# A change to a kernel

A Trainium2 kernel in raw Bass. Each change is traced through the code before it is run; then its result is given, and at the end why.

## The inputs

From the reference program:

~~~python
kernel_name = 'mk_flamingo_gated_d1_seqx_r4_aa39e7'
~~~

The reference program's inputs, by name, type and shape:

~~~text
x: float32 [4, 512, 256]
ctx_1024: float32 [4, 512, 256]
g_xattn: float32 [1]
g_ffn: float32 [1]
L0_ffn_router_w: float32 [8, 256]
L0_ffn_rg: float32 [8, 256, 1024]
L0_ffn_ru: float32 [8, 256, 1024]
L0_ffn_rd: float32 [8, 1024, 256]
L0_ffn_sg: float32 [256, 2048]
L0_ffn_su: float32 [256, 2048]
L0_ffn_sd: float32 [2048, 256]
~~~

## The kernel

This version passes the check below. Parts that the changes do not touch are left out, as marked.

~~~python
from contextlib import ExitStack
import concourse.bass as bass
from concourse import mybir
ALU = mybir.AluOpType
ACT = mybir.ActivationFunctionType
F32 = mybir.dt.float32
F16 = mybir.dt.float16
I32 = mybir.dt.int32
AX_X = mybir.AxisListType.X
P = 128
BIG = 1e30
BIG_ROW = 1000.0
LN_EPS = 1e-5
RMS_EPS = 1.1920928955078125e-07
CAPACITY_FACTOR = 1.25
Y_SCALE = 64.0
W_SCALE = 256.0
A_SCALE = 16.0
LAG = 2
WARM_UP = 32
def flamingo_dtw_moe(nc, x, folded, g_xattn, g_ffn, router_w, rg, ru, rd, sg, su, sd, out, stop=None):
    B, SEQ, H = x.shape
    E, _, IR = rg.shape
    IS = sg.shape[1]
    T = B * SEQ
    W = T // P
    NJ = P // B
    KC = H // P
    NI = SEQ // P
    HALF = SEQ // 2
    NP = NJ // 2
    BW = SEQ // NP
    CW = BW + 1
    SKEW = 2
    S = HALF + SKEW * (NP - 1)
    ROWS = [32, 32, 64, 64, 64]
    RC = max(ROWS)
    NC = len(ROWS)
    ROW_0 = [sum(ROWS[:m]) for m in range(NC)]
    PER_BANK = [P * 2 // n for n in ROWS]
    PARTS = [(m, q) for m in range(NC) for q in range(BW // PER_BANK[m])]
    PARTS_TO = [sum(m <= c for m, _ in PARTS) for c in range(NC)]
    WQ = 4
    NW = BW // WQ
    CAP = int(CAPACITY_FACTOR * T / E)
    NG = 4
    WG = W // NG
    GT = WG * P
    NO_SLOT = 4 * E * CAP
    IC, IC_E = IS // P, IR // P
    TILES_E = [(m, min(P, CAP - m)) for m in range(0, CAP, P)]
    EX_STORES = 16 * 3
    ORDER = [1, 2, 0, 3]
    JOBS = [("shared", g) for g in ORDER[:2]] + [("expert", e) for e in range(E)] + [("shared", g) for g in ORDER[2:]]
    CHUNKS = [(n, kind, i, c) for n, (kind, i) in enumerate(JOBS) for c in range(IC if kind == "shared" else IC_E)]
    NCH = len(CHUNKS)
    FIRST_CHUNK = [next(q for q, ch in enumerate(CHUNKS) if ch[0] == n) for n in range(len(JOBS))] + [NCH]
    PIECE = 1024
    PIECES = 3 * KC * IR // PIECE
    split_at = {}
    for e in range(E):
# ... lines 62 to 65 left out
    LATE_TURN = 2
    ROUTER_FROM = 4
    BASE_AT = ROUTER_FROM + 5
    router_stages = {ROUTER_FROM: (0,), ROUTER_FROM + 1: (1,), ROUTER_FROM + 2: (2,), ROUTER_FROM + 3: (3, 4),
                     BASE_AT: (5,), BASE_AT + 1: (6, 7), BASE_AT + 2: (8,)}
    OUT_SCALE = 1.0 / (A_SCALE * W_SCALE)
    assert [n for _, n in TILES_E] == [P, P, P // 2]
    assert NJ == 32 and H == 2 * P and SEQ == 4 * P and W == 16
    with ExitStack() as stack:
        def sb(name, shape, dt=F32):
            return stack.enter_context(nc.sbuf_tensor(name, shape, dt))
        def sem(name):
            return stack.enter_context(nc.semaphore(name))
        bank = [stack.enter_context(nc.psum_tensor(f"bank{i}", [P, 512], F32)) for i in range(8)]
        X = sb("x_rows", [P, W, H])
        region_a = sb("region_a", [P, 3 * KC * T])
        region_c = sb("region_c", [P, W * H])
        region_d = sb("region_d", [P, BW * (S + 2) // 2])
        region_e = sb("region_e", [P, (S + 2) * CW])
        region_f = sb("region_f", [P, (S + 1) * CW])
# ... lines 86 to 92 left out
        table = region_e[:, :].rearrange("p (s c) -> p s c", c=CW)
        cost = region_f[:, :].rearrange("p (s c) -> p s c", c=CW)
        halves = BW * S // 2
        is_left = region_d[:, 0:halves].bitcast(F16).rearrange("p (w s) -> p w s", w=BW)
        no_up = region_e[:, 0:halves].bitcast(F16).rearrange("p (w s) -> p w s", w=BW)
        leave = region_f[:, 0:halves].bitcast(F16).rearrange("p (w s) -> p w s", w=BW)
        leave_b = region_f[:, halves:2 * halves].bitcast(F16).rearrange("p (w s) -> p w s", w=BW)
        entered = region_e[:, halves:halves + BW * HALF // 2].bitcast(F16).rearrange("p (w i) -> p w i", w=BW)
        left = region_e[:, 0:BW * HALF // 2].bitcast(F16).rearrange("p (w i) -> p w i", w=BW)
        pathT = region_d[:, 0:W * SEQ // 2].bitcast(F16).rearrange("p (n w b j) -> p n w b j", n=NI, w=W, b=B)
# ... lines 103 to 117 left out
        slots = nc.dram_tensor("slots", (E * CAP, 2 * H), F16).ap()
        ex_rows = nc.dram_tensor("ex_rows", (E * CAP, H), F32).ap()
        exT = sb("exT", [P, 2, 2 * KC, CAP], F16)
# ... lines 121 to 145 left out
        ctx_norm = sb("ctx_norm", [P, HALF])
        raw = sb("raw", [P, 2, PIECE])
        picked = raw[:, 0, :].rearrange("p (r d n) -> p r d n", r=2, d=2)
        end_pick = raw[:, 1, 0:NP * BW].rearrange("p (s w) -> p s w", w=BW)
        ends = raw[:, 1, NP * BW:NP * BW + 8 * CW].rearrange("p (n w) -> p n w", w=CW)
        ln_norm = sb("ln_norm", [P, 2, W])
        lane_norm = sb("lane_norm", [P, BW])
        sq_dump = sb("sq_dump", [P, 2, H])
# ... lines 154 to 168 left out
        at_pos = sb("at_pos", [P, NP])
# ... lines 170 to 197 left out
        min_done = sem("min_done")
        scan_done = sem("scan_done")
# ... lines 200 to 219 left out
        prod_ready = sem("prod_ready")
        picked_done = sem("picked_done")
        summed = sem("summed")
        clamped = sem("clamped")
        skewed = [sem(f"skewed{m}") for m in range(NC)]
        raw_loaded = [sem(f"raw_loaded{i}") for i in range(2)]
        masks_done = sem("masks_done")
        offers_done = sem("offers_done")
        offers_ready = sem("offers_ready")
        forced_done = sem("forced_done")
        leave_parts = sem("leave_parts")
        leave_done = sem("leave_done")
        on_path_done = sem("on_path_done")
        raw_hi_done = sem("raw_hi_done")
        raw_scaled = sem("raw_scaled")
        raw_lo_done = sem("raw_lo_done")
        router_loaded = sem("router_loaded")
        zeros_set = sem("zeros_set")
        slots_zeroed = sem("slots_zeroed")
# ... lines 239 to 278 left out
            def __init__(self, semaphore):
                self.semaphore, self.n = semaphore, 0
            def link(self, eng, instruction):
                self.n += 1
                instruction.then_inc(self.semaphore, 1)
                eng.wait_ge(self.semaphore, self.n)
            def mark(self, instruction):
                self.n += 1
                instruction.then_inc(self.semaphore, 1)
                return self.n
        def store_expert(sp, e):
            full = sum(n == P for _, n in TILES_E)
            r = e * CAP
            sp.wait_ge(ex_out_moved, 2 * (e + 1))
            sp.dma_start(ex_rows[r:r + full * P, :].rearrange("(m p) h -> p m h", p=P),
                         ex_out[:, e % 2, 0:full, :]).then_inc(ex_stored, 16)
            m, n = TILES_E[full]
            for c in range(2):
                sp.dma_start(ex_rows[r + m:r + m + n, c * P:(c + 1) * P],
                             ex_out[c * n:(c + 1) * n, e % 2, full, 0:P]).then_inc(ex_stored, 16)
        def raw_piece(n):
            m, r = divmod(n, 4)
            if m == 2:
                return sd[4 * r * P:4 * (r + 1) * P, :].rearrange("(i p) h -> p i h", p=P)
            k, half = divmod(r, 2)
            return (sg, su)[m][k * P:(k + 1) * P, half * PIECE:(half + 1) * PIECE]
        def split_piece(n, z):
            m, r = divmod(n, 4)
            if m == 2:
                return down16[:, z, 4 * r:4 * (r + 1), :].rearrange("p i h -> p (i h)")
            k, half = divmod(r, 2)
            return gu16[:, m, z, k, half * PIECE:(half + 1) * PIECE]
        def group_of_bank(n):
            g, c = divmod(n, 2)
            return NW - 1 - g, c
        PAIRS = [g * WG // 2 + c for g in ORDER for c in range(WG // 2)]
        GROUPS_FOR = [NW - 1] * (W // 4) + [NW] * (W // 4)
        def half(t, h):
            return t.rearrange("p (g w) -> p g w", g=NG)[:, slice(1, 3) if h == 0 else slice(0, NG, NG - 1), :]
        @block.sync
        def _(sp):
            sp.dma_start(X[:, :, :], x.rearrange("b (l w) h -> (b l) w h", w=W)).then_inc(x_loaded, 16)
            sp.dma_start(ctx_rows, folded.rearrange("b d (c p) h -> p (b d c) h", p=P)).then_inc(ctx_loaded, 16)
            for n, g in enumerate((g_xattn, g_ffn)):
                sp.dma_start(gates[:, n:n + 1], g.partition_broadcast(P)).then_inc(small_loaded, 16)
            for k in range(KC):
                sp.dma_start(rw[:, k, :], router_w[:, k * P:(k + 1) * P].rearrange("e p -> p e"),
                             allow_slow_non_contiguous=True).then_inc(router_loaded, 16)
            for m in range(NC):
                sp.wait_ge(dist_done, PARTS_TO[m])
                if m == 0:
                    sp.wait_ge(pads_set, 3)
                    sp.wait_ge(border_set, 1)
                for j in range(NP):
                    r = 2 + ROW_0[m] + SKEW * j
                    sp.dma_start(table[j:P:NP, r:r + ROWS[m], :], dist[j:P:NP, m % 2, 0:ROWS[m], :]).then_inc(skewed[m], 16)
            sp.wait_ge(dist_done, len(PARTS))
            for n in range(12):
                if n >= 2:
                    sp.wait_ge(raw_lo_done, n - 1)
                sp.dma_start(raw[:, n % 2, :] if n < 8 else raw[:, n % 2, :].rearrange("p (i h) -> p i h", h=H),
                             raw_piece(n)).then_inc(raw_loaded[n % 2], 16)
            sp.wait_ge(zeros_set, 1)
            for n in range(E * CAP // P):
                sp.dma_start(slots[n * P:(n + 1) * P, :], end_pick[:, :, :].rearrange(
                    "p s w -> p (s w)")[:, 0:H].bitcast(F16)).then_inc(slots_zeroed, 16)
            def load_expert(u):
                e, m = divmod(u, 3)
                src = (rg[e], ru[e], rd[e])[m].rearrange("(k p) i -> p k i", p=P)
                sp.dma_start(ex_raw[u % 2].rearrange("p (k i) -> p k i", k=src.shape[1]), src).then_inc(ex_raw_loaded[u % 2], 16)
            sp.wait_ge(pathT_ready, 2 * NW)
            load_expert(0)
            sp.wait_ge(x2_done, W // 2)
            load_expert(1)
            tiles_full = sum(n == P for _, n in TILES_E)
            sp.wait_ge(ex_lo_done, KC)
            load_expert(2)
            sp.wait_ge(scattered, 16 * 2 * W)
            for e in range(E):
                if e:
                    sp.wait_ge(exT_ready, 2 * e)
                r = e * CAP
                sp.dma_start(ex_in[:, 0:tiles_full, :, :], slots[r:r + tiles_full * P, :].rearrange(
                    "(m p) (z h) -> p m z h", p=P, z=2)).then_inc(ex_in_loaded, 16)
                for m, n in TILES_E[tiles_full:]:
                    sp.dma_start(ex_in[0:n, m // P, :, :], slots[r + m:r + m + n, :].rearrange(
                        "p (z h) -> p z h", z=2)).then_inc(ex_in_loaded, 16)
                for u in range(max(3 * e + 2, 3), min(3 * e + 5, 3 * E)):
                    sp.wait_ge(ex_lo_done, (u - 1) * KC)
                    load_expert(u)
                if e:
                    store_expert(sp, e - 1)
            store_expert(sp, E - 1)
            outs = out.rearrange("b (l w) h -> (b l) w h", w=W)
            for k, g in enumerate(ORDER):
                sp.wait_ge(shared_added, 2 * (k + 1))
                sp.wait_ge(routed_added, 2 * WG * (k + 1))
                sp.dma_start(outs[:, g * WG:(g + 1) * WG, :], X[:, g * WG:(g + 1) * WG, :]).then_inc(stored, 16)
            sp.wait_ge(stored, 16 * NG)
        @block.gpsimd
        def _(pool):
            pool.memset(ident[:, :], 0.0).then_inc(consts, 1)
            pool.memset(ident16[:, :], 0.0).then_inc(consts, 1)
            pool.memset(ones[:, :], 1.0).then_inc(consts, 1)
            pool.memset(ln_eps[:, :], LN_EPS).then_inc(consts, 1)
# ... lines 384 to 386 left out
            pool.wait_ge(consts, 6)
            pool.tensor_scalar(iota_less[:, :], iota[:, :], 0.5, None, ALU.subtract).then_inc(consts, 1)
            for m in (ident, ident16):
                pool.affine_select(out=m[:, :], in_=m[:, :], compare_op=ALU.not_equal, fill=1.0,
# ... lines 391 to 402 left out
            pool.wait_ge(lane_norm_ready, 1)
            pool.memset(region_e[:, 0:(SKEW * (NP - 1) + 2) * CW], 0.0).then_inc(pads_set, 1)
            pool.memset(region_e[:, (HALF + 2) * CW:(S + 2) * CW], 0.0).then_inc(pads_set, 1)
            pool.wait_ge(pads_set, 2)
            pool.memset(table[:, 0, 0:1], BIG).then_inc(pads_set, 1)
            pool.wait_ge(norm_ready, 1)
            pool.memset(cost[:, 0, 1:CW], BIG).then_inc(top_set, 1)
            pool.wait_ge(lane_norm_done, 1)
            pool.wait_ge(ctx_norm_done, 2)
            n_sum = 0
            for n, (m, q) in enumerate(PARTS):
                V, R = PER_BANK[m], ROWS[m]
# ... lines 415 to 421 left out
                        pool.wait_ge(summed, n_sum)
                    pool.tensor_tensor(total, total, part, ALU.add).then_inc(summed, 1)
                    n_sum += 1
            for n in range(12):
                pool.wait_ge(raw_scaled, n + 1)
                pool.tensor_tensor(split_piece(n, 1), raw[:, n % 2, :], split_piece(n, 0), ALU.subtract).then_inc(raw_lo_done, 1)
            pool.memset(earlier[:, :], 1.0).then_inc(consts, 1)
            pool.memset(rms_eps[:, :], RMS_EPS).then_inc(consts, 1)
            pool.memset(goes_on[:, :, :], 1.0).then_inc(consts, 1)
# ... lines 431 to 435 left out
            pool.memset(goes_on[:, :, 0:1], 0.0).then_inc(consts, 1)
            pool.affine_select(out=earlier[:, :], in_=earlier[:, :], compare_op=ALU.is_gt, fill=0.0,
                               base=0, pattern=[[1, P]], channel_multiplier=-1).then_inc(consts, 1)
            pool.wait_ge(masks_done, 2)
            for w in range(BW):
                pool.tensor_tensor(leave[:, w, :], is_left[:, w, :], iota[:, :], ALU.mult).then_inc(leave_parts, 1)
                pool.tensor_tensor(leave_b[:, w, :], no_up[:, w, :], iota_less[:, :], ALU.mult).then_inc(leave_parts, 1)
            pool.wait_ge(leave_done, 1)
            pool.memset(end_pick[:, :, :], 0.0).then_inc(zeros_set, 1)
            for b in range(B):
                pool.wait_ge(ctx_hi_done, b + 1)
                s = slice(b * NI, (b + 1) * NI)
                pool.tensor_tensor(ctx16[:, 1, s, :], ctx_rows[:, s, :], ctx16[:, 0, s, :],
                                   ALU.subtract).then_inc(ctx_lo_done, 1)
            pool.wait_ge(slots_zeroed, 16 * (E * CAP // P))
            pool.wait_ge(y_lo_done, NG)
            pool.wait_ge(y_hi_done, NG)
            pool.wait_ge(to_slot_done, 1)
# ... lines 454 to 468 left out
        def _(act):
            def move_yT(n):
                act.wait_ge(yT_ready, 2 * n + 1)
                act.activation(yT[:, ORDER[n], 0, :, :], bank[6][:, :].bitcast(F16).rearrange("p (k n) -> p k n", k=KC),
                               ACT.Copy).then_inc(yT_moved_act, 1)
            def move_pathT(g):
                for n in (2 * g, 2 * g + 1):
                    q, c = group_of_bank(n)
                    f, v = divmod(WQ * q, W)
                    src = bank[n % 4][:, :].rearrange("p (w b l) -> p w b l", w=WQ, b=B)
                    act.wait_ge(pathT_ready, n + 1)
                    act.activation(pathT[:, c, v:v + WQ, :, f:NJ:2], src[:, :, :, 0:NP], ACT.Copy).then_inc(pathT_moved, 1)
                    act.activation(pathT[:, 2 + c, W - WQ - v:W - v, :, 1 - f:NJ:2], src[:, ::-1, :, NJ - 1:NP - 1:-1],
                                   ACT.Copy).then_inc(pathT_moved, 1)
            def move_ctxT(n):
                b, k = divmod(n, KC)
                act.wait_ge(ctxT_ready, n + 1)
                act.activation(ctxT[:, k, b * SEQ:(b + 1) * SEQ], bank[n % 4][:, :], ACT.Copy).then_inc(ctxT_moved, 1)
            act.wait_ge(consts, 4)
            act.wait_ge(bn_done, 1)
# ... lines 489 to 491 left out
            for n in range(KC * W // 4):
                q, k = divmod(n, KC)
                act.wait_ge(lnT_ready, n + 1)
                for f in range(2):
                    w = W * f + 4 * q
                    act.activation(lnT[:, k, w:w + 4, :, 0:NP],
                                   bank[4 + n % 4][:, :].rearrange("p (w b j f) -> p f w b j", w=4, b=B, f=2)[:, f],
                                   ACT.Copy, scale=-2.0).then_inc(lnT_moved_act, 1)
            act.wait_ge(ln1_done, W)
            for w in range(W):
# ... lines 502 to 506 left out
            for n in range(len(PARTS) + 1):
                if n < len(PARTS):
                    V = PER_BANK[PARTS[n][0]]
                    act.wait_ge(prod_ready, n + 1)
                    if n >= 2:
                        act.wait_ge(clamped, n - 1)
                        act.wait_ge(dist_done, n - 1)
                    for d, mine in enumerate((chain0, chain1)):
                        act.activation(picked[:, n % 2, d, :].rearrange("p (w i) -> p w i", w=V),
                                       bank[1 + n % 3][:, :].rearrange("p (w d i) -> p d w i", w=V, d=2)[:, d],
                                       ACT.Copy, scale=mine).then_inc(picked_done, 1)
                if n:
                    r = n - 1
                    m, q = PARTS[r]
                    V = PER_BANK[m]
# ... lines 522 to 525 left out
                        act.wait_ge(skewed[m - 2], 16 * NP)
                    act.activation(dist[:, m % 2, 0:ROWS[m], 1 + V * q:1 + V * (q + 1)].rearrange("p i w -> p w i"),
                                   picked[:, r % 2, 0, :].rearrange("p (w i) -> p w i", w=V), ACT.Sqrt).then_inc(dist_done, 1)
            for n in range(12):
                act.wait_ge(raw_loaded[n % 2], 16 * (n // 2 + 1))
                act.activation(split_piece(n, 0), raw[:, n % 2, :], ACT.Copy, scale=W_SCALE).then_inc(raw_hi_done, 1)
                act.activation(raw[:, n % 2, :], raw[:, n % 2, :], ACT.Copy, scale=W_SCALE).then_inc(raw_scaled, 1)
            act.wait_ge(router_loaded, 16 * KC)
            act.activation(rw16[:, 0, :, :], rw[:, :, :], ACT.Copy, scale=W_SCALE).then_inc(rw_hi_done, 1)
            act.wait_ge(small_loaded, 32)
            act.activation(tanhs[:, :], gates[:, :], ACT.Tanh).then_inc(tanh_done, 1)
            act.wait_ge(leave_done, 1)
            for b in range(B):
                s = slice(b * NI, (b + 1) * NI)
                act.activation(ctx16[:, 0, s, :], ctx_rows[:, s, :], ACT.Copy).then_inc(ctx_hi_done, 1)
            for g in range(NW):
                move_pathT(g)
            for h in range(2):
                if h:
                    for n in range(2):
                        move_yT(n)
                act.wait_ge(bn2_done, h + 1)
                act.activation(half(rstd[:, 0, :], h), half(mv[:, :, 1], h), ACT.Sqrt, bias=ln_eps[:, 0:1]).then_inc(std2_done, 1)
                for n in (2 * h, 2 * h + 1):
                    s = slice(ORDER[n] * WG, (ORDER[n] + 1) * WG)
                    act.wait_ge(yn_done, (n + 1) * WG)
                    act.activation(y16[:, s, 0, :], yn[:, s, :], ACT.Copy).then_inc(y_hi_done, 1)
            act.wait_ge(msq_done, 1)
            act.activation(msq[:, 1, :], msq[:, 0, :], ACT.Sqrt, scale=1.0 / Y_SCALE ** 2, bias=rms_eps[:, 0:1]).then_inc(rms_done, 1)
            for q in range(NCH + 1):
                if q < NCH:
# ... lines 557 to 561 left out
                    act.activation(gated[q % 2][:, 0:cols], bank[q % 2][:, 0:cols], ACT.Silu,
                                   scale=1.0 / (Y_SCALE * W_SCALE)).then_inc(silu_done, 1)
                if q >= 1:
                    r = q - 1
                    cols = GT if CHUNKS[r][1] == "shared" else CAP
                    act.wait_ge(gated_done, q)
                    if r >= 4:
                        act.wait_ge(down_done, r - 3)
                    act.activation(act16[:, r % 4, 0, 0:cols], act32[r % 2][:, 0:cols], ACT.Copy).then_inc(act_hi_done, 1)
                if q == LATE_TURN:
                    for n in range(2, NG):
                        move_yT(n)
                if q == ROUTER_FROM:
                    act.wait_ge(shifted, 1)
                    act.activation(probs[:, :, :], probs[:, :, :], ACT.Exp).then_inc(exp_done, 1)
                for e, j in split_at.get(q, ()):
# ... lines 578 to 584 left out
                    act.activation(ex_gu[e % 2][:, 0, j * PIECE:(j + 1) * PIECE],
                                   ex_raw[m % 2][:, k * PIECE:(k + 1) * PIECE], ACT.Copy,
                                   scale=W_SCALE).then_inc(ex_hi_done, 1)
                if q in turn_at:
                    e = turn_at[q]
                    act.wait_ge(exT_ready, 2 * e + 1)
                    act.activation(exT[:, e % 2, 0:KC, :], bank[6][:, :].bitcast(F16)[:, 0:KC * CAP].rearrange(
                        "p (k n) -> p k n", k=KC), ACT.Copy).then_inc(exT_moved_act, 1)
                job = next((n for n in range(len(JOBS)) if FIRST_CHUNK[n + 1] + LAG - 1 == q), None)
                if job is not None and JOBS[job][0] == "expert":
# ... lines 595 to 598 left out
                    act.activation(ex_out[:, e % 2, 0:2, :], bank[4][:, :].rearrange("p (m h) -> p m h", m=2),
                                   ACT.Copy).then_inc(ex_out_moved, 1)
                    act.activation(ex_out[:, e % 2, 2, 0:P], bank[5][:, 0:P], ACT.Copy).then_inc(ex_out_moved, 1)
        @block.vector
        def _(dve):
            step = Count(dve_step)
            def link(instruction):
                step.link(dve, instruction)
# ... lines 607 to 623 left out
            nc.vector.tensor_scalar(dist[:, :, :, 0].rearrange("p m i -> p (m i)"), iota[:, 0:2 * RC], 0.0, border,
                                    ALU.is_ge, ALU.mult).then_inc(border_set, 1)
            dve.wait_ge(x_loaded, 16)
            for w in range(W):
# ... lines 628 to 635 left out
            for w in range(W):
                nc.vector.tensor_scalar(ln1[:, w, :], X[:, w, :], mv[:, w, 0:1], rstd[:, 1, w:w + 1],
                                        ALU.subtract, ALU.mult).then_inc(ln1_done, 1)
            link(nc.vector.memset(spread, 0.0))
            for f in range(2):
# ... lines 641 to 656 left out
            dve.wait_ge(norm_ready, 1)
            nc.vector.tensor_scalar(ctx_norm[:, :], bank[0][:, 0:HALF], chain0, None, ALU.mult).then_inc(ctx_norm_done, 1)
            dve.wait_ge(ctx_norm_done, 1)
            nc.vector.scalar_tensor_tensor(out=ctx_norm[:, :], in0=bank[0][:, HALF:SEQ], scalar=chain1,
                                           in1=ctx_norm[:, :], op0=ALU.mult, op1=ALU.add).then_inc(ctx_norm_done, 1)
            dve.wait_ge(lane_norm_ready, 1)
            nc.vector.tensor_copy(lane_norm[:, :], bank[4][:, 0:BW]).then_inc(lane_norm_done, 1)
            link(nc.vector.tensor_scalar(cost[:, 0, 0:1], border, -1.0, BIG, ALU.mult, ALU.add))
            dve.wait_ge(top_set, 1)
            to_next = [l - (l % NP > 0) for l in range(NJ)]
            for s in range(S):
                if s in ROW_0:
                    dve.wait_ge(skewed[ROW_0.index(s)], 16 * NP)
                if s:
                    dve.wait_ge(scan_done, s)
                nc.vector.tensor_tensor(table[:, s, 1:CW], cost[:, s, 1:CW], cost[:, s, 0:BW],
                                        ALU.min).then_inc(min_done, 1)
                dve.wait_ge(min_done, s + 1)
                if s:
                    dve.wait_ge(shift_done, s)
                nc.vector.tensor_tensor_scan(out=cost[:, s + 1, :], data0=table[:, s, :], data1=table[:, s + 2, :],
                                             initial=BIG, op0=ALU.min, op1=ALU.add).then_inc(scan_done, 1)
                nc.vector.stream_shuffle(table[:, s + 1, 0:1], cost[:, s, BW:CW], to_next).then_inc(shift_done, 1)
            dve.wait_ge(scan_done, S)
            dve.wait_ge(shift_done, S)
            dve.wait_ge(skewed[NC - 1], 16 * NP)
            at_left = cost[:, 1:S + 1, 0:BW].rearrange("p s w -> p w s")
            at_diag = cost[:, 0:S, 0:BW].rearrange("p s w -> p w s")
            at_up = cost[:, 0:S, 1:CW].rearrange("p s w -> p w s")
            least = table[:, 0:S, 1:CW].rearrange("p s w -> p w s")
            nc.vector.tensor_tensor(is_left, at_left, least, ALU.is_lt).then_inc(masks_done, 1)
            dve.wait_ge(raw_lo_done, 12)
            link(nc.vector.tensor_tensor(end_pick[:, :, :], cost[:, HALF:HALF + SKEW * (NP - 1) + 1:SKEW, 1:CW],
                                         at_pos[:, :].unsqueeze(2).broadcast_to((P, NP, BW)), ALU.mult))
            dve.wait_ge(masks_done, 1)
            nc.vector.tensor_tensor(no_up, at_up, at_diag, ALU.is_ge).then_inc(masks_done, 1)
            last_meet = step.mark(nc.vector.tensor_reduce(ends[:, 0, 0:BW], end_pick[:, :, :].rearrange("p s w -> p w s"),
                                                          AX_X, ALU.add))
            beside = [NJ - 1 - l if l < NP else l for l in range(NJ)]
# ... lines 696 to 758 left out
            def keep_last(w):
                return step.mark(v.tensor_copy(last_back[:, w, :], back[:, (w + 1) % 2, HALF:HALF + SKEW * (NP - 1) + 1:SKEW]))
            step.mark(v.memset(back[:, :, 0:1], 0.0))
            link(v.tensor_copy(back[:, 0, 1:S + 1], iota[:, :]))
            dve.wait_ge(masks_done, 2)
            for w in range(BW):
                a = w % 2
                step.mark(v.tensor_tensor(pick[:, 0, :], no_up[:, w, :], back[:, a, 0:S], ALU.mult))
# ... lines 767 to 804 left out
            v.tensor_tensor(forced, outside[:, 0, :].unsqueeze(2).broadcast_to((P, BW, NP)),
                            at_last[:, :].unsqueeze(1).broadcast_to((P, BW, NP)), ALU.mult).then_inc(forced_done, 1)
            dve.wait_ge(leave_parts, 2 * BW)
            link(v.tensor_tensor(leave, leave, leave_b, ALU.max))
            dve.wait_ge(forced_done, 1)
            last_cells = leave[:, :, HALF - 1:S:SKEW]
            v.tensor_tensor(last_cells, last_cells, forced, ALU.max).then_inc(leave_done, 1)
            dve.wait_ge(leave_done, 1)
            def mark_left(w):
                v.tensor_scalar(left[:, w, :], iota_row[:, :], left_after[:, w:w + 1], None, ALU.is_lt).then_inc(on_path_done, 1)
            def after_group(w):
                return step.mark(v.tensor_tensor(left_after[:, w:w + WQ], leave_at[:, w:w + WQ], outside[:, 1, w:w + WQ], ALU.add))
# ... lines 817 to 833 left out
            nc.vector.scalar_tensor_tensor(out=rw16[:, 1, :, :], in0=rw[:, :, :], scalar=W_SCALE,
                                           in1=rw16[:, 0, :, :], op0=ALU.mult, op1=ALU.subtract).then_inc(rw_lo_done, 1)
            def normalise(h):
                dve.wait_ge(std2_done, h + 1)
# ... lines 838 to 842 left out
                for n in (2 * h, 2 * h + 1):
                    for w in range(ORDER[n] * WG, (ORDER[n] + 1) * WG):
                        nc.vector.tensor_scalar(yn[:, w, :], X[:, w, :], mv[:, w, 0:1], rstd[:, 1, w:w + 1],
                                                ALU.subtract, ALU.mult).then_inc(yn_done, 1)
                if h:
                    link(nc.vector.tensor_tensor(msq[:, 0, :], mv[:, :, 1], rstd[:, 1, :], ALU.mult))
                    nc.vector.tensor_tensor(msq[:, 0, :], msq[:, 0, :], rstd[:, 1, :], ALU.mult).then_inc(msq_done, 1)
            def low_half(n):
                s = slice(ORDER[n] * WG, (ORDER[n] + 1) * WG)
                dve.wait_ge(y_hi_done, n + 1)
                dve.wait_ge(yn_done, (n + 1) * WG)
                nc.vector.tensor_tensor(y16[:, s, 1, :], yn[:, s, :], y16[:, s, 0, :], ALU.subtract).then_inc(y_lo_done, 1)
            def move_yT(n):
                dve.wait_ge(yT_ready, 2 * n + 2)
                nc.vector.tensor_copy(yT[:, ORDER[n], 1, :, :], bank[7][:, :].bitcast(F16).rearrange("p (k n) -> p k n", k=KC))\
                    .then_inc(yT_moved_dve, 1)
# ... lines 859 to 885 left out
            def over_e(row):
                return row.unsqueeze(1).broadcast_to(all_e)
# ... lines 888 to 949 left out
            def add_routed(n):
                w = ORDER[n // WG] * WG + n % WG
                for k in range(2):
                    dve.wait_ge(gathered[ORDER[n // WG]], 16 * 2 * WG)
                    if k:
                        dve.wait_ge(routed_added, 2 * n + 1)
                    nc.vector.scalar_tensor_tensor(out=X[:, w, :], in0=gathered_rows[:, w, k, :],
                                                   scalar=per_tok[:, 3 + k, w:w + 1], in1=X[:, w, :],
                                                   op0=ALU.mult, op1=ALU.add).then_inc(routed_added, 1)
            def add_shared(g):
                for h in range(2):
                    w = g * WG + 2 * h
                    nc.vector.scalar_tensor_tensor(out=X[:, w:w + 2, :], in0=bank[4 + h][:, :].rearrange(
                        "p (w h) -> p w h", w=2), scalar=out_gate[:, 0:1], in1=X[:, w:w + 2, :],
                        op0=ALU.mult, op1=ALU.add).then_inc(shared_added, 1)
# ... lines 965 to 1009 left out
        def _(pe):
            def warm_up(products):
                for _ in range(products):
                    pe.matmul(bank[7][:, 0:P], ident[:, :], ident[:, :], start=True, stop=True)
# ... lines 1014 to 1043 left out
            def lane_norms():
                pe.wait_ge(spread_done, 2)
                pe.wait_ge(ln_norm_turned, 1)
                for f in range(2):
                    o = bank[4][:, W * f:W * (f + 1)]
                    pe.matmul(o, spread[:, 0, f, :], ln_norm[:, 0, :], start=True, stop=False)
                    last = pe.matmul(o, spread[:, 1, f, :], ln_norm[:, 1, :], start=False, stop=True)
                last.then_inc(lane_norm_ready, 1)
            for n, (m, q) in enumerate(PARTS):
                V, R = PER_BANK[m], ROWS[m]
# ... lines 1054 to 1057 left out
                for v in range(V):
                    for k in range(KC):
                        rows = ctxT[:, k, :].rearrange("p (b d i) -> p b d i", b=B, d=2)
                        for b in range(B):
                            last = pe.matmul(bank[1 + n % 3][NJ * b:NJ * (b + 1), 2 * R * v:2 * R * (v + 1)],
                                             lnT[:, k, V * q + v, b, :], rows[:, b, :, ROW_0[m]:ROW_0[m] + R],
                                             start=(k == 0), stop=(k == KC - 1))
                last.then_inc(prod_ready, 1)
            pe.wait_ge(offers_done, 1)
            pe.matmul(bank[0][:, 0:3 * NP], same_batch[:, :], offers[:, 0:3, :].rearrange("p n j -> p (n j)"),
                      start=True, stop=True).then_inc(offers_ready, 1)
            def turn_path(g):
                for n in (2 * g, 2 * g + 1):
                    q, c = group_of_bank(n)
                    pe.wait_ge(on_path_done, min(2 * WQ * (g + 1) + WQ, 2 * BW))
                    if n >= 4:
                        pe.wait_ge(pathT_moved, 2 * (n - 3))
                    for v in range(WQ):
                        o = bank[n % 4][:, v * P:(v + 1) * P]
                        rows = slice(c * P, (c + 1) * P)
                        pe.matmul(o, entered[:, WQ * q + v, rows], ident16[:, :], start=True, stop=False)
                        last = pe.matmul(o, left[:, WQ * q + v, rows], minus_ident16[:, :], start=False, stop=True)
                    last.then_inc(pathT_ready, 1)
# ... lines 1081 to 1104 left out
            def turn_y(n):
                pe.wait_ge(y_hi_done, n + 1)
                pe.wait_ge(y_lo_done, n + 1)
                pe.wait_ge(x2_done, W // 2)
                for z in range(2):
                    if n:
                        pe.wait_ge((yT_moved_act, yT_moved_dve)[z], n)
                    for k in range(KC):
                        for c in range(WG):
                            last = pe.transpose(bank[6 + z][:, :].bitcast(F16)[:, (k * WG + c) * P:(k * WG + c + 1) * P],
                                                y16[:, ORDER[n] * WG + c, z, k * P:(k + 1) * P], ident16[:, :])
                    last.then_inc(yT_ready, 1)
# ... lines 1117 to 1119 left out
            def logits():
                pe.wait_ge(yT_moved_act, NG)
                pe.wait_ge(yT_moved_dve, NG)
                pe.wait_ge(rw_lo_done, 1)
                for w in range(W):
                    g, c = divmod(w, WG)
                    for n, (k, (zy, zw)) in enumerate((k, p) for k in range(KC) for p in pairs):
                        last = pe.matmul(bank[7][:, w * E:(w + 1) * E], yT[:, g, zy, k, c * P:(c + 1) * P], rw16[:, zw, k, :],
                                         start=(n == 0), stop=(n == 3 * KC - 1))
                last.then_inc(logits_ready, 1)
# ... lines 1130 to 1146 left out
            def down(q):
                n, kind, i, c = CHUNKS[q]
                tiles = [(m * P, P) for m in range(WG)] if kind == "shared" else TILES_E
                for t, (m, rows) in enumerate(tiles):
                    for za, zw in pairs:
                        weights = down16[:, zw, c, :] if kind == "shared" else \
                            ex_gu[i % 2][:, zw, 2 * KC * IR + c * H:2 * KC * IR + (c + 1) * H]
                        first = c == 0 and t % 2 == 0 and (za, zw) == pairs[0]
                        final = q + 1 == FIRST_CHUNK[n + 1] and (za, zw) == pairs[-1]
                        if rows == P:
                            last = pe.matmul(bank[4 + t // 2][:, (t % 2) * H:(t % 2 + 1) * H],
                                             act16[:, q % 4, za, m:m + rows], weights,
                                             start=first, stop=final, skip_group_check=True)
                            continue
                        for h in range(2):
                            last = pe.matmul(bank[4 + t // 2][h * rows:(h + 1) * rows, 0:P],
                                             act16[:, q % 4, za, m:m + rows], weights[:, h * P:(h + 1) * P],
                                             start=first, stop=final, skip_group_check=True)
                last.then_inc(down_done, 1)
            for q in range(NCH + LAG):
                if q < NCH:
                    n, kind, i, c = CHUNKS[q]
                    if kind == "shared" and q == 0:
                        pe.wait_ge(raw_lo_done, 12)
                        pe.wait_ge(yT_moved_act, 2)
                        pe.wait_ge(yT_moved_dve, 2)
                    if kind == "expert" and c == 0:
# ... lines 1174 to 1180 left out
                if q >= LAG:
# ... lines 1182 to 1187 left out
                            pe.wait_ge(shared_added, 2 * sum(k == "shared" for k, _ in JOBS[:n]))
                        else:
                            pe.wait_ge(ex_out_moved, 2 * (JOBS[n - 1][1] + 1))
                    pe.wait_ge(act_lo_done, r + 1)
                    down(r)
                if q == LATE_TURN:
                    for n in range(2, NG):
# ... lines 1195 to 1213 left out
_INS = ["x", "folded", "g_xattn", "g_ffn", "L0_ffn_router_w", "L0_ffn_rg", "L0_ffn_ru", "L0_ffn_rd",
        "L0_ffn_sg", "L0_ffn_su", "L0_ffn_sd"]
_OUTS = [((4, 512, 256), "float32")]
def kernel(**inputs):
# ... lines 1218 to 1226 left out
    for name in _INS:
        a = _np.ascontiguousarray(inputs[name])
        arrays[f"in_{name}_dram"] = a
        args.append(nc.dram_tensor(f"in_{name}_dram", a.shape, _mybir.dt.from_np(a.dtype), kind="ExternalInput").ap())
    for i, (shape, dtype) in enumerate(_OUTS):
        dt = _mybir.dt.from_np(_np.dtype(dtype))
        args.append(nc.dram_tensor(f"out_{i}_dram", shape, dt, kind="ExternalOutput").ap())
# ... lines 1234 to 1237 left out
~~~

## The check

Each version is built for the chip and then run in the instruction-level simulator with its race detector on. The run must end, and the outputs must be finite and agree with the reference within bounds. A version can fail by a data race, a semaphore race, a deadlock, NaN or inf, wrong values, a read of memory that it has not written, or a refusal by the build. The simulator fills memory that was never written with NaN and refuses most reads of bytes that still belong to an earlier tile.

## Change 1, to the kernel above

~~~diff
--- before.py
+++ after.py
@@ -55,6 +55,10 @@
     CHUNKS = [(n, kind, i, c) for n, (kind, i) in enumerate(JOBS) for c in range(IC if kind == "shared" else IC_E)]
     NCH = len(CHUNKS)
     FIRST_CHUNK = [next(q for q, ch in enumerate(CHUNKS) if ch[0] == n) for n in range(len(JOBS))] + [NCH]
+    MASK_FROM, MASK_ROWS = S // 2 - 2, 2
+    N_MASKS = S // MASK_ROWS
+    SPLIT_EARLY, SPLIT_BEFORE, SPLIT_AFTER = range(0, 6), range(6, 8), range(8, 10)
+    split_beside = {1: 10, 2: 11}
     PIECE = 1024
     PIECES = 3 * KC * IR // PIECE
     split_at = {}
@@ -93,10 +97,10 @@
         table = region_e[:, :].rearrange("p (s c) -> p s c", c=CW)
         cost = region_f[:, :].rearrange("p (s c) -> p s c", c=CW)
         halves = BW * S // 2
-        is_left = region_d[:, 0:halves].bitcast(F16).rearrange("p (w s) -> p w s", w=BW)
-        no_up = region_e[:, 0:halves].bitcast(F16).rearrange("p (w s) -> p w s", w=BW)
+        no_up = region_d[:, 0:halves].bitcast(F16).rearrange("p (w s) -> p w s", w=BW)
+        is_left = region_a[:, 3 * KC * T - halves:3 * KC * T].bitcast(F16).rearrange("p (w s) -> p w s", w=BW)
         leave = region_f[:, 0:halves].bitcast(F16).rearrange("p (w s) -> p w s", w=BW)
-        leave_b = region_f[:, halves:2 * halves].bitcast(F16).rearrange("p (w s) -> p w s", w=BW)
+        leave_b = region_e[:, 0:halves].bitcast(F16).rearrange("p (w s) -> p w s", w=BW)
         entered = region_e[:, halves:halves + BW * HALF // 2].bitcast(F16).rearrange("p (w i) -> p w i", w=BW)
         left = region_e[:, 0:BW * HALF // 2].bitcast(F16).rearrange("p (w i) -> p w i", w=BW)
         pathT = region_d[:, 0:W * SEQ // 2].bitcast(F16).rearrange("p (n w b j) -> p n w b j", n=NI, w=W, b=B)
@@ -146,8 +150,10 @@
         ctx_norm = sb("ctx_norm", [P, HALF])
         raw = sb("raw", [P, 2, PIECE])
         picked = raw[:, 0, :].rearrange("p (r d n) -> p r d n", r=2, d=2)
-        end_pick = raw[:, 1, 0:NP * BW].rearrange("p (s w) -> p s w", w=BW)
-        ends = raw[:, 1, NP * BW:NP * BW + 8 * CW].rearrange("p (n w) -> p n w", w=CW)
+        exT32 = exT[:, :, :, :].rearrange("p a k n -> p (a k n)").bitcast(F32)
+        end_pick = exT32[:, 0:NP * BW].rearrange("p (s w) -> p s w", w=BW)
+        ends = exT32[:, NP * BW:NP * BW + 8 * CW].rearrange("p (n w) -> p n w", w=CW)
+        zeros = exT32[:, 1280 - H:1280]
         ln_norm = sb("ln_norm", [P, 2, W])
         lane_norm = sb("lane_norm", [P, BW])
         sq_dump = sb("sq_dump", [P, 2, H])
@@ -223,7 +229,9 @@
         clamped = sem("clamped")
         skewed = [sem(f"skewed{m}") for m in range(NC)]
         raw_loaded = [sem(f"raw_loaded{i}") for i in range(2)]
-        masks_done = sem("masks_done")
+        is_left_done = sem("is_left_done")
+        no_up_done = sem("no_up_done")
+        ends_picked = sem("ends_picked")
         offers_done = sem("offers_done")
         offers_ready = sem("offers_ready")
         forced_done = sem("forced_done")
@@ -333,15 +341,18 @@
                     r = 2 + ROW_0[m] + SKEW * j
                     sp.dma_start(table[j:P:NP, r:r + ROWS[m], :], dist[j:P:NP, m % 2, 0:ROWS[m], :]).then_inc(skewed[m], 16)
             sp.wait_ge(dist_done, len(PARTS))
-            for n in range(12):
+            def load_piece(n):
                 if n >= 2:
                     sp.wait_ge(raw_lo_done, n - 1)
                 sp.dma_start(raw[:, n % 2, :] if n < 8 else raw[:, n % 2, :].rearrange("p (i h) -> p i h", h=H),
                              raw_piece(n)).then_inc(raw_loaded[n % 2], 16)
+            for n in SPLIT_EARLY:
+                load_piece(n)
             sp.wait_ge(zeros_set, 1)
             for n in range(E * CAP // P):
-                sp.dma_start(slots[n * P:(n + 1) * P, :], end_pick[:, :, :].rearrange(
-                    "p s w -> p (s w)")[:, 0:H].bitcast(F16)).then_inc(slots_zeroed, 16)
+                sp.dma_start(slots[n * P:(n + 1) * P, :], zeros.bitcast(F16)).then_inc(slots_zeroed, 16)
+            for n in range(len(SPLIT_EARLY), 12):
+                load_piece(n)
             def load_expert(u):
                 e, m = divmod(u, 3)
                 src = (rg[e], ru[e], rd[e])[m].rearrange("(k p) i -> p k i", p=P)
@@ -377,6 +388,7 @@
             sp.wait_ge(stored, 16 * NG)
         @block.gpsimd
         def _(pool):
+            pool.memset(zeros, 0.0).then_inc(zeros_set, 1)
             pool.memset(ident[:, :], 0.0).then_inc(consts, 1)
             pool.memset(ident16[:, :], 0.0).then_inc(consts, 1)
             pool.memset(ones[:, :], 1.0).then_inc(consts, 1)
@@ -422,9 +434,11 @@
                         pool.wait_ge(summed, n_sum)
                     pool.tensor_tensor(total, total, part, ALU.add).then_inc(summed, 1)
                     n_sum += 1
-            for n in range(12):
-                pool.wait_ge(raw_scaled, n + 1)
-                pool.tensor_tensor(split_piece(n, 1), raw[:, n % 2, :], split_piece(n, 0), ALU.subtract).then_inc(raw_lo_done, 1)
+            def low_halves(pieces):
+                for n in pieces:
+                    pool.wait_ge(raw_scaled, n + 1)
+                    pool.tensor_tensor(split_piece(n, 1), raw[:, n % 2, :], split_piece(n, 0), ALU.subtract).then_inc(raw_lo_done, 1)
+            low_halves(SPLIT_EARLY)
             pool.memset(earlier[:, :], 1.0).then_inc(consts, 1)
             pool.memset(rms_eps[:, :], RMS_EPS).then_inc(consts, 1)
             pool.memset(goes_on[:, :, :], 1.0).then_inc(consts, 1)
@@ -436,17 +450,18 @@
             pool.memset(goes_on[:, :, 0:1], 0.0).then_inc(consts, 1)
             pool.affine_select(out=earlier[:, :], in_=earlier[:, :], compare_op=ALU.is_gt, fill=0.0,
                                base=0, pattern=[[1, P]], channel_multiplier=-1).then_inc(consts, 1)
-            pool.wait_ge(masks_done, 2)
+            pool.wait_ge(is_left_done, N_MASKS)
+            pool.wait_ge(no_up_done, 1)
+            pool.wait_ge(ends_picked, 1)
             for w in range(BW):
                 pool.tensor_tensor(leave[:, w, :], is_left[:, w, :], iota[:, :], ALU.mult).then_inc(leave_parts, 1)
                 pool.tensor_tensor(leave_b[:, w, :], no_up[:, w, :], iota_less[:, :], ALU.mult).then_inc(leave_parts, 1)
-            pool.wait_ge(leave_done, 1)
-            pool.memset(end_pick[:, :, :], 0.0).then_inc(zeros_set, 1)
             for b in range(B):
                 pool.wait_ge(ctx_hi_done, b + 1)
                 s = slice(b * NI, (b + 1) * NI)
                 pool.tensor_tensor(ctx16[:, 1, s, :], ctx_rows[:, s, :], ctx16[:, 0, s, :],
                                    ALU.subtract).then_inc(ctx_lo_done, 1)
+            low_halves(range(len(SPLIT_EARLY), 12))
             pool.wait_ge(slots_zeroed, 16 * (E * CAP // P))
             pool.wait_ge(y_lo_done, NG)
             pool.wait_ge(y_hi_done, NG)
@@ -526,20 +541,28 @@
                         act.wait_ge(skewed[m - 2], 16 * NP)
                     act.activation(dist[:, m % 2, 0:ROWS[m], 1 + V * q:1 + V * (q + 1)].rearrange("p i w -> p w i"),
                                    picked[:, r % 2, 0, :].rearrange("p (w i) -> p w i", w=V), ACT.Sqrt).then_inc(dist_done, 1)
-            for n in range(12):
-                act.wait_ge(raw_loaded[n % 2], 16 * (n // 2 + 1))
-                act.activation(split_piece(n, 0), raw[:, n % 2, :], ACT.Copy, scale=W_SCALE).then_inc(raw_hi_done, 1)
-                act.activation(raw[:, n % 2, :], raw[:, n % 2, :], ACT.Copy, scale=W_SCALE).then_inc(raw_scaled, 1)
+            def high_halves(pieces):
+                for n in pieces:
+                    act.wait_ge(raw_loaded[n % 2], 16 * (n // 2 + 1))
+                    act.activation(split_piece(n, 0), raw[:, n % 2, :], ACT.Copy, scale=W_SCALE).then_inc(raw_hi_done, 1)
+                    act.wait_ge(raw_hi_done, n + 1)
+                    act.activation(raw[:, n % 2, :], raw[:, n % 2, :], ACT.Copy, scale=W_SCALE).then_inc(raw_scaled, 1)
+            high_halves(SPLIT_EARLY)
             act.wait_ge(router_loaded, 16 * KC)
             act.activation(rw16[:, 0, :, :], rw[:, :, :], ACT.Copy, scale=W_SCALE).then_inc(rw_hi_done, 1)
             act.wait_ge(small_loaded, 32)
             act.activation(tanhs[:, :], gates[:, :], ACT.Tanh).then_inc(tanh_done, 1)
-            act.wait_ge(leave_done, 1)
+            act.wait_ge(is_left_done, N_MASKS)
+            act.wait_ge(no_up_done, 1)
+            act.wait_ge(ends_picked, 1)
             for b in range(B):
                 s = slice(b * NI, (b + 1) * NI)
                 act.activation(ctx16[:, 0, s, :], ctx_rows[:, s, :], ACT.Copy).then_inc(ctx_hi_done, 1)
+            act.wait_ge(leave_done, 1)
+            high_halves(SPLIT_BEFORE)
             for g in range(NW):
                 move_pathT(g)
+            high_halves(SPLIT_AFTER)
             for h in range(2):
                 if h:
                     for n in range(2):
@@ -568,6 +591,8 @@
                     if r >= 4:
                         act.wait_ge(down_done, r - 3)
                     act.activation(act16[:, r % 4, 0, 0:cols], act32[r % 2][:, 0:cols], ACT.Copy).then_inc(act_hi_done, 1)
+                if q in split_beside:
+                    high_halves((split_beside[q],))
                 if q == LATE_TURN:
                     for n in range(2, NG):
                         move_yT(n)
@@ -671,6 +696,14 @@
                     dve.wait_ge(scan_done, s)
                 nc.vector.tensor_tensor(table[:, s, 1:CW], cost[:, s, 1:CW], cost[:, s, 0:BW],
                                         ALU.min).then_inc(min_done, 1)
+                if s == MASK_FROM:
+                    dve.wait_ge(prod_ready, len(PARTS))
+                if 0 <= s - MASK_FROM < N_MASKS:
+                    m = MASK_ROWS * (s - MASK_FROM)
+                    nc.vector.tensor_tensor(is_left[:, :, m:m + MASK_ROWS],
+                                            cost[:, m + 1:m + MASK_ROWS + 1, 0:BW].rearrange("p s w -> p w s"),
+                                            table[:, m:m + MASK_ROWS, 1:CW].rearrange("p s w -> p w s"),
+                                            ALU.is_lt).then_inc(is_left_done, 1)
                 dve.wait_ge(min_done, s + 1)
                 if s:
                     dve.wait_ge(shift_done, s)
@@ -679,17 +712,12 @@
                 nc.vector.stream_shuffle(table[:, s + 1, 0:1], cost[:, s, BW:CW], to_next).then_inc(shift_done, 1)
             dve.wait_ge(scan_done, S)
             dve.wait_ge(shift_done, S)
+            nc.vector.tensor_tensor(end_pick[:, :, :], cost[:, HALF:HALF + SKEW * (NP - 1) + 1:SKEW, 1:CW],
+                                    at_pos[:, :].unsqueeze(2).broadcast_to((P, NP, BW)), ALU.mult).then_inc(ends_picked, 1)
             dve.wait_ge(skewed[NC - 1], 16 * NP)
-            at_left = cost[:, 1:S + 1, 0:BW].rearrange("p s w -> p w s")
-            at_diag = cost[:, 0:S, 0:BW].rearrange("p s w -> p w s")
-            at_up = cost[:, 0:S, 1:CW].rearrange("p s w -> p w s")
-            least = table[:, 0:S, 1:CW].rearrange("p s w -> p w s")
-            nc.vector.tensor_tensor(is_left, at_left, least, ALU.is_lt).then_inc(masks_done, 1)
-            dve.wait_ge(raw_lo_done, 12)
-            link(nc.vector.tensor_tensor(end_pick[:, :, :], cost[:, HALF:HALF + SKEW * (NP - 1) + 1:SKEW, 1:CW],
-                                         at_pos[:, :].unsqueeze(2).broadcast_to((P, NP, BW)), ALU.mult))
-            dve.wait_ge(masks_done, 1)
-            nc.vector.tensor_tensor(no_up, at_up, at_diag, ALU.is_ge).then_inc(masks_done, 1)
+            nc.vector.tensor_tensor(no_up, cost[:, 0:S, 1:CW].rearrange("p s w -> p w s"),
+                                    cost[:, 0:S, 0:BW].rearrange("p s w -> p w s"), ALU.is_ge).then_inc(no_up_done, 1)
+            dve.wait_ge(ends_picked, 1)
             last_meet = step.mark(nc.vector.tensor_reduce(ends[:, 0, 0:BW], end_pick[:, :, :].rearrange("p s w -> p w s"),
                                                           AX_X, ALU.add))
             beside = [NJ - 1 - l if l < NP else l for l in range(NJ)]
@@ -760,7 +788,8 @@
                 return step.mark(v.tensor_copy(last_back[:, w, :], back[:, (w + 1) % 2, HALF:HALF + SKEW * (NP - 1) + 1:SKEW]))
             step.mark(v.memset(back[:, :, 0:1], 0.0))
             link(v.tensor_copy(back[:, 0, 1:S + 1], iota[:, :]))
-            dve.wait_ge(masks_done, 2)
+            dve.wait_ge(no_up_done, 1)
+            dve.wait_ge(is_left_done, N_MASKS)
             for w in range(BW):
                 a = w % 2
                 step.mark(v.tensor_tensor(pick[:, 0, :], no_up[:, w, :], back[:, a, 0:S], ALU.mult))
@@ -1167,7 +1196,7 @@
                 if q < NCH:
                     n, kind, i, c = CHUNKS[q]
                     if kind == "shared" and q == 0:
-                        pe.wait_ge(raw_lo_done, 12)
+                        pe.wait_ge(raw_lo_done, 8)
                         pe.wait_ge(yT_moved_act, 2)
                         pe.wait_ge(yT_moved_dve, 2)
                     if kind == "expert" and c == 0:
@@ -1188,6 +1217,8 @@
                             pe.wait_ge(shared_added, 2 * sum(k == "shared" for k, _ in JOBS[:n]))
                         else:
                             pe.wait_ge(ex_out_moved, 2 * (JOBS[n - 1][1] + 1))
+                    if n == 0 and c % 4 == 0:
+                        pe.wait_ge(raw_lo_done, 9 + c // 4)
                     pe.wait_ge(act_lo_done, r + 1)
                     down(r)
                 if q == LATE_TURN:
~~~

### Trace

1. Hunks in order.
 - Constants: `MASK_FROM`, `MASK_ROWS`, `N_MASKS`, and the split ranges.
 - Views: `no_up` goes to region_d, `is_left` to the tail of region_a, `leave_b` to region_e.
 - `end_pick`, `ends` and `zeros` go into exT.
 - Semaphores: `masks_done` becomes `is_left_done`, `no_up_done` and `ends_picked`.
 - sync: pieces 0..5, then the slot zeroing, then pieces 6..11.
 - gpsimd: early memset of `zeros`; low halves in two parts; new waits before `leave`.
 - scalar: high halves in four parts, with a wait on `raw_hi_done`.
 - vector: `is_left` is computed in 143 strips inside the scan loop; `end_pick` and `no_up` follow the loop; waits are renamed.
 - tensor: `raw_lo_done` 8 at the first chunk, then `9 + c // 4` before the down products.

2. Sizes. NJ = 128/4 = 32, NP = 16, BW = 32, CW = 33, HALF = 256, so S = 256 + 2·15 = 286. `MASK_FROM` = 143 − 2 = 141 and `N_MASKS` = 143. `halves` = 32·286/2 = 4576 words. region_a has 3·2·2048 = 12288 words, so `is_left` spans 7712..12288. The view is in bounds.

3. exT space. exT has 2·4·320 = 2560 F16 elements, or 1280 words. `end_pick` takes 0..512, `ends` 512..776 and `zeros` 1024..1280. They are disjoint. The memset writes all 256 words of `zeros` before sync passes `zeros_set` 1, and 256 F32 words viewed as F16 give 512 columns, the width of a slot row. The later writer `exT[:, e % 2, ...]` follows the scatter, which follows `pool.wait_ge(slots_zeroed, 16 * (E * CAP // P))`, so the zeroing reads are finished by then.

4. Does a strip overwrite live lnT or ctxT bytes? The exact layout of region_a is left out. At s = 141 the vector engine executes `dve.wait_ge(prod_ready, len(PARTS))`, so every distance product has finished. All readers of those operands are closed by that line.

5. Does each strip read finished cost rows? The scan at step s writes `cost[:, s + 1, :]`, and at the top of step s `dve.wait_ge(scan_done, s)` makes rows up to s complete. The strip reads `cost[:, m + 1:m + MASK_ROWS + 1, 0:BW]` and `table[:, m:m + MASK_ROWS, 1:CW]`.
 - First trip, s = 141: m = 0, cost rows 1..2, table rows 0..1. Both are complete.
 - Middle trip, s = 212: m = 142, cost rows 143..144, table rows 142..143. Both are complete.
 - s = 280: m = 278, cost rows 279..280, table rows 278..279. Row 280 came from scan 279, covered by `scan_done` 280. This is the last safe trip.

6. s = 281: m = 280. The table rows are 280 and 281. Row 281 is written by the `tensor_tensor(table[:, s, 1:CW], ..., ALU.min)` immediately in front. The matching `dve.wait_ge(min_done, s + 1)` stands after the strip, so at this point only `min_done` 281 has been observed and 282 is needed. This is a vector-engine read directly behind a write with no completion wait. The Trainium skill's VectorE page says that the DRAIN does not make a same-engine read-after-write safe and that a following read can be stale. Nothing orders the two accesses: `scan_done` 281 and `prod_ready` concern other instructions.

7. The same strip reads cost rows 281 and 282. Row 282 is written by the scan of this very step, issued later. The strip therefore sees whatever was in region_f, which may be unwritten. The trips after it are worse.
 - s = 282: m = 282, cost rows 283..284, table rows 282..283. Table row 282 again comes from the min just issued, row 283 from the next step.
 - s = 283: m = 284, cost rows 285..286, table rows 284..285, all produced at later steps.
 
 No strip after the loop repairs these rows. The old full-size `is_left` came after `dve.wait_ge(scan_done, S)` and `shift_done` S; that ordering went with the removed block.

8. Do those rows matter? `leave` and the back recurrence read all 286 positions of `is_left[:, w, :]`, and block j = 15 has its real rows at offset 30, ending at 285. Wrong masks there reach the path as well, but only after the accesses of step 6.

9. Remaining vector hunk. `end_pick` reads cost after `scan_done` S. The reduce waits for `ends_picked` 1. `no_up` goes to region_d, where the printed lines place only `pathT` otherwise, and its first printed readers wait for `no_up_done`. `leave` on gpsimd overwrites cost after `is_left_done` 143, `no_up_done` 1 and `ends_picked` 1, so the printed cost readers have ended; any use in the partly omitted align and find_meeting is unseen. `leave_b` overwrites table after the last strip, which is also waited for.

10. Could the piece schedule deadlock? The early pieces 0..5 are scaled and subtracted before the mask wait. Sync's piece 6 needs `raw_lo_done` 5, piece 7 needs 6; both are met. Scalar handles 6 and 7 after `leave_done`, 8 and 9 after the path moves, 10 and 11 at turns q = 1 and 2. Gpsimd reaches its second part once `ctx_hi_done` 4 has come, which scalar raises before `leave_done` is needed. Tensor needs 8 at q = 0, 9 for c = 0, 10 for c = 4, 11 for c = 8 and 12 for c = 12. Pieces 10 and 11 at scalar turns 1 and 2 do not depend on down products: `down_done` is awaited only for r ≥ 4, `high_halves` stands before `move_yT` in turn 2, and tensor issues the chunk products of a turn before its down products. No cycle appears.

11. Piece data. Scalar's new `act.wait_ge(raw_hi_done, n + 1)` counts in piece order 0..11, so it is met by the instruction just before it. Loads of piece n reuse raw[n % 2] after `raw_lo_done` n − 1, which covers piece n − 2. Both close.

12. Weighing. The split schedule and the moved buffers hold on the printed lines. The strip schedule outruns the scan: from s = 281 it reads a table row whose min has not been awaited, on every schedule. The unwritten or stale cost rows and the wrong path values belong to the same trips, but the unordered write and read of table row 281 is the most certain thing for a race detector. The forecast is a data race on the table, with a read of unwritten cost or wrong values as the alternatives.

Verdict before the run: it fails with a data race (chance of passing: 3 in 100).

### Result

The version failed with a data race.

~~~text
RaceCondition: Single-core race (core 0)
READ(region_e) without proper synchronization with prior op WRITE(region_e) which is DVE instruction #1076, but this READ is only synchronized with DVE instructions through #1074.
Prior Instruction I-4259 : DVE TensorTensor wait:S[scan_done]>=281 out=[dt.float32@region_e_set+9274:[[9504, 128], [1, 32]]] in=[dt.float32@region_f_set+9274:[[9471, 128], [1, 32]], dt.float32@region_f_set+9273:[[9471, 128], [1, 32]]] op=AluOpType.min  update:S[min_done]++1
Current Instruction I-4260 : DVE TensorTensor out=[dt.float16@region_a_set+15704:[[24576, 128], [286, 32], [1, 2]]] in=[dt.float32@region_f_set+9273:[[9471, 128], [1, 32], [33, 2]], dt.float32@region_e_set+9241:[[9504, 128], [1, 32], [33, 2]]] op=AluOpType.is_lt  update:S[is_left_done]++1
~~~

## Trying a fix

Step 6 found this fault: instruction #1076 (I-4259) is the min of row 281, output offset 9274 = 281·33 + 1; I-4260 is the m = 280 strip, whose table read starts at 9241 = 280·33 + 1 and includes row 281. DVE knowledge ends at #1074.

~~~diff
--- before.py
+++ after.py
@@ -56,5 +56,5 @@
     NCH = len(CHUNKS)
     FIRST_CHUNK = [next(q for q, ch in enumerate(CHUNKS) if ch[0] == n) for n in range(len(JOBS))] + [NCH]
-    MASK_FROM, MASK_ROWS = S // 2 - 2, 2
+    MASK_FROM, MASK_ROWS = S // 2 + 1, 2
     N_MASKS = S // MASK_ROWS
     SPLIT_EARLY, SPLIT_BEFORE, SPLIT_AFTER = range(0, 6), range(6, 8), range(8, 10)
@@ -690,4 +690,10 @@
             dve.wait_ge(top_set, 1)
             to_next = [l - (l % NP > 0) for l in range(NJ)]
+            def mask_strip(n):
+                m = MASK_ROWS * n
+                nc.vector.tensor_tensor(is_left[:, :, m:m + MASK_ROWS],
+                                        cost[:, m + 1:m + MASK_ROWS + 1, 0:BW].rearrange("p s w -> p w s"),
+                                        table[:, m:m + MASK_ROWS, 1:CW].rearrange("p s w -> p w s"),
+                                        ALU.is_lt).then_inc(is_left_done, 1)
             for s in range(S):
                 if s in ROW_0:
@@ -700,9 +706,5 @@
                     dve.wait_ge(prod_ready, len(PARTS))
                 if 0 <= s - MASK_FROM < N_MASKS:
-                    m = MASK_ROWS * (s - MASK_FROM)
-                    nc.vector.tensor_tensor(is_left[:, :, m:m + MASK_ROWS],
-                                            cost[:, m + 1:m + MASK_ROWS + 1, 0:BW].rearrange("p s w -> p w s"),
-                                            table[:, m:m + MASK_ROWS, 1:CW].rearrange("p s w -> p w s"),
-                                            ALU.is_lt).then_inc(is_left_done, 1)
+                    mask_strip(s - MASK_FROM)
                 dve.wait_ge(min_done, s + 1)
                 if s:
@@ -713,4 +715,5 @@
             dve.wait_ge(scan_done, S)
             dve.wait_ge(shift_done, S)
+            mask_strip(N_MASKS - 1)
             nc.vector.tensor_tensor(end_pick[:, :, :], cost[:, HALF:HALF + SKEW * (NP - 1) + 1:SKEW, 1:CW],
                                     at_pos[:, :].unsqueeze(2).broadcast_to((P, NP, BW)), ALU.mult).then_inc(ends_picked, 1)
~~~

With MASK_FROM at 144, the strip at step s ends at table row 2s − 287 and cost row 2s − 286, within the awaited rows s − 1 and s. Steps 144 to 285 issue 142 strips; the one after the loop covers rows 284 and 285 and brings is_left_done to 143. The remaining risk is an overlap in region_a or exT, or a split-schedule wait, that rests on left-out lines and that the first race hid. Chance of passing: 85 in 100.

The patched version passed the check.

The pass confirms that strips from step 144, with one after the loop, leave no race and give right values in the simulator; the patched version was not run on a chip. It cures the fault: each strip reads awaited rows. It gives up three steps of the early start and the last strip's place inside the loop. The moved buffers and the split schedule passed only together, so neither is proven alone. No other printed place needs mending.

## Why change 1 failed

The rule comes from the code and the message: a strip may read only rows whose writers the vector engine has already waited for. Before the change, the wait for `min_done` S in the last step covered the table rows that the one full-size `is_left` read, and the wait for `scan_done` S covered its cost rows.

A chip would be harmed. In program order some cost rows are read before their scan, and the min's row is read with no wait behind its write. Chip behaviour was not run.

The trace in hindsight. Steps 5 and 6 decided it, and the message confirms the pair they name. Step 7's second fault, cost rows read before their scan, has no run of its own; the patched version does not have it, since strips there read cost rows up to 284 in the loop and 285..286 after it. Step 4 rested on the left-out layout of region_a, and step 10 on left-out chunk code. The patched version keeps the moved buffers and the split piece schedule, so its pass clears those doubts for the simulator only.

To carry over. When a whole-array operation is cut into strips inside the loop that produces its input, compare the highest row read with the highest row already waited for at the last trips, because strips that advance faster than the producer can be safe early and overrun it late.
